# A change to a kernel

A Trainium2 kernel in raw Bass. Each change is traced through the code before it is run; then its result is given, and at the end why.

## The inputs

The reference program's inputs, by name, type and shape:

~~~text
x: float32 [6250, 128]
src: int32 [100000]
dst: int32 [100000]
edge_attr_128: float32 [100000, 128]
edge_attr_16: float32 [100000, 16]
edge_weight: float32 [100000]
L0_gnn_Wm1: float32 [306, 128]
L0_gnn_bm1: float32 [128]
L0_gnn_Wm2: float32 [128, 128]
L0_gnn_bm2: float32 [128]
L0_gnn_Wm3: float32 [128, 128]
L0_gnn_bm3: float32 [128]
L0_gnn_Wu1: float32 [256, 128]
L0_gnn_bu1: float32 [128]
L0_gnn_Wu2: float32 [128, 128]
L0_gnn_bu2: float32 [128]
L0_gnn_Wi1: float32 [128, 128]
L0_gnn_bi1: float32 [128]
L0_gnn_Wi2: float32 [128, 128]
L0_gnn_bi2: float32 [128]
L1_gnn_att_w: float32 [1, 384]
L1_gnn_att_b: float32 [1]
~~~

## The kernel

This version passes the check below. Parts that the changes do not touch are left out, as marked.

~~~python
import math
N, E, H = 6250, 100000, 128
P = 128
NB = 49
NP = NB * P
ME = 512
M = 196
LASTB = E - ME
DUP = M * ME - E
TR = 6400
K = 4
RAD = 50
GRP = 4
W = 78
TOP = NP - W
FULL = NB - 1
NE, NGP, NOD = 8, 6, 4
NRD, NVAL, NQW = 6, 3, 4
NWN, NO2, NPR = 4, 4, 2
NCT, NCO, NCP = 7, 6, 3
RC = H + 3
GROUPS = ((62, 6, 504, 408), (51, 5, 404, 324), (39, 4, 296, 232), (27, 3, 188, 148), (17, 2, 104, 80))
NG = len(GROUPS)
FIRST = [sum(q[0] for q in GROUPS[:i]) for i in range(NG)]
LAST = [sum(q[0] for q in GROUPS[:i + 1]) - 1 for i in range(NG)]
CAP = [q[1] * P for q in GROUPS]
FILL = 4
NCST = 264
STAGE = 9400
def edge0(m):
    return min(m * ME, LASTB)
def group_of(m):
    return next(i for i in range(NG) if m <= LAST[i])
def make_units():
    out = []
    for g, (_, k, _, _) in enumerate(GROUPS):
        nb = min(3, 6 // k)
        out += [(g, b, min(nb, NB - b), 0, k) for b in range(0, NB, nb)]
    return out
def make_nodes():
    done = [min(M, math.ceil(math.sqrt(2 * P * (j + 1) / N) * E / ME) + 2) for j in range(NPAIR - 2)] + [M, M]
    tick = []
    for k in done:
        tick.append(max(k + 8, tick[-1] + 5) if tick else k + 8)
    return done, tick
NPAIR = 25
NDONE, NTICK = make_nodes()
PAIRS = [list(range(2 * j, min(2 * j + 2, NB))) for j in range(NPAIR)]
EARLY = 14
BATCH = ((0, 2 * EARLY), (2 * EARLY, NB))
FIRSTB = NTICK[EARLY - 1] + 5
FIRSTB += FIRSTB + EARLY + 7 in NTICK
R0 = M - 6
LASTT = NTICK[-1] + 5
RL = LASTT - R0
RE = RL - 2
FREE, NFREE = 896, 20
C1 = LAST[0] + 1
NEARLY = C1
NQ, NM = P - W, N // (P - W)
NLK = 4
assert NQ * NM == N and NM < P
def limits():
    low = [2 * P * sum(1 for k in NDONE[:-2] if k <= m) for m in range(M)]
    high = [FREE - W if m < NFREE else 2 * EARLY * P - W if m < NEARLY else TOP for m in range(M)]
    return low, high
UNITS = make_units()
NU = len(UNITS)
N0 = sum(1 for q in UNITS if q[0] == 0)
SKIP = 3
# ... lines 71 to 84 left out
def unit_at(k):
    u = k if k < N0 else k - SKIP if k >= N0 + SKIP else NU
    return u if u < NU else None
UTICK = make_ticks()
def make_fills():
    out = []
    for g, (_, k, mn, mnl) in enumerate(GROUPS):
        for r in range(mn, k * P, 28):
            out.append((g, 0, FULL, r, min(r + 28, k * P)))
        out.append((g, FULL, NB, mnl, k * P))
    return out
FILLS = make_fills()
USED = {"z0": 2, "zx": 1, "z1": 1, "brow": 48, "cst": 16, "risrc": 64, "ridst": 64, "ld": 224, "c0": 1, "c1": 5,
        "b3": 48, "r0": 12, "rt": 8, "r1": 8, "r2": 12, "xt": 13, "xtc": 13, "r3": 8, "bsr": 1, "relrow": 3, "rd": 64, "rb": 1,
        "rel": 2, "flag": 1, "c2": 5, "wt": 2, "c3": 1, "wready": 1, "pp": 13, "pv": 13, "qp": 13, "qv": 13, "tp": 208, "tq": 208,
        "acc0": 2, "lim": 16}
class Eng:
    def __init__(self, e, met=(), base=()):
        self.e, self.met, self.base = e, dict(met), dict(base)
    def wait_ge(self, sem, value):
        if value > 0:
            value += self.base.get(sem.name, 0)
        if self.met.get(sem.name, 0) < value:
            self.e.wait_ge(sem, value)
            self.met[sem.name] = value
class Region:
    def __init__(self, t, size):
        self.t, self.size, self.off = t, size, 0
    def take(self, shape, dt, words):
        assert self.off + words <= self.size
        v = self.t[:, self.off:self.off + words]
        self.off += words
        if dt is not None:
            v = v.bitcast(dt)
        if len(shape) == 2:
            v = v.rearrange("p (a b) -> p a b", a=shape[0])
        if len(shape) == 3:
            v = v.rearrange("p (a b c) -> p a b c", a=shape[0], b=shape[1])
        return v
PRO = ("z0", "zx", "z1", "brow", "cst", "risrc", "ridst", "ld", "c0", "c1", "b3", "r0", "rt", "r1", "r2", "xt", "xtc",
       "r3", "bsr", "relrow", "rd", "rb", "rel", "flag", "c2", "wt", "c3", "wready", "pp", "pv", "qp", "qv", "tp", "tq",
       "acc0", "lim") + tuple(f"pt{i}" for i in range(6))
LAYER = (tuple(f"rb{i}" for i in range(3)) + tuple(f"qw{i}" for i in range(NQW)) + tuple(f"gp{i}" for i in range(NGP))
# ... lines 128 to 130 left out
NODES = ("n0", "nz", "nu", "n1", "nt", "n2", "nr", "n3", "nx", "mvs", "dv", "ac", "chain", "rstd", "xn", "sq", "dots",
         "abt", "abc", "abw")
ROWS = (tuple(f"ea{i}" for i in range(NE)) + tuple(f"sc{i}" for i in range(NE)) + tuple(f"wn{i}" for i in range(NWN))
        + ("odr", "bwp", "dm", "lb", "rp", "acce", "zacc"))
REST = tuple(f"ct{i}" for i in range(NCT)) + ("abb", "coh", "apc", "cpr", "cas", "clg", "csg", "cmm", "cev", "fd", "f0", "f1", "f2", "r",
                                            "f5", "f6", "out")
GENERAL = ("gat", "sc0", "sc1", "sc2", "sc3", "ix", "tz", "wb", "rsq", "rad", "h1p", "h1", "h2p", "h2", "oh", "ohp", "oht", "selp",
           "sel", "rp", "rs", "idx", "ea", "dot", "cnt", "tl", "np", "ht", "z1p", "z1", "u", "ut", "uc", "z2", "r",
           "y", "xy", "hs", "dv", "ac", "chain", "abp", "mkp", "lg", "at", "oha", "smm", "f", "out", "x", "xt", "xtc", "z")
def gnn_kernel(nc, A, out):
# ... lines 141 to 144 left out
    ALU, ACT, AX = mybir.AluOpType, mybir.ActivationFunctionType, mybir.AxisListType
    V, S, T, G, SP = nc.vector, nc.scalar, nc.tensor, nc.gpsimd, nc.sync
    COEFF = -0.5 / (10.0 / 49.0) ** 2
    ctx = ExitStack()
    with ctx:
        def sb(name, shape, dt=f32):
            return ctx.enter_context(nc.sbuf_tensor(name, shape, dt))
        def dr(name, shape, dt=f32):
            return nc.dram_tensor(name, shape, dt, kind="Internal").ap()
        def region(name, size):
            return Region(sb(name, [P, size]), size)
        def take(reg, shape, dt=f32):
            n = 1
            for k in shape:
                n *= k
            return reg.take(shape, None if dt == f32 else dt, n // 2 if dt == bf16 else n)
        s = {n: ctx.enter_context(nc.semaphore(n)) for n in PRO + LAYER + NODES + ROWS + REST}
        g = dict(zip(GENERAL, [s[n] for n in REST] + [s[n] for n in PRO if n in USED and n not in ("ld", "b3", "lim")]))
        banks = [ctx.enter_context(nc.psum_tensor(f"bank{i}", [P, 512], f32)) for i in range(8)]
# ... lines 164 to 236 left out
        SETS = (("s", "src", 0), ("d", "dst", 1))
        SPANS = ((P, 0), (M - P, P))
        def doubled(t):
            return t[:, 0:DUP // P, M - 1], t[0:DUP % P, DUP // P:DUP // P + 1, M - 1]
        LOADED = ((wm3, A["L0_gnn_Wm3"]),
# ... lines 242 to 252 left out
        LASTROWS = ((0, 96), (96, N - FULL * P))
        def prologue_sp(e):
# ... lines 255 to 257 left out
            def index_rows(name, u):
                for e0, n, p0, j in ((0, P, 0, 0), (P * ME, 64, 0, 1), ((P + 64) * ME, 3, 64, 1), (LASTB, 1, 67, 1)):
                    SP.dma_start(rows[p0:p0 + n, u, j, :], A[name][e0:e0 + n * ME].rearrange(
                        "(m e) -> m e", e=ME)).then_inc(s["ri" + name], 16)
# ... lines 262 to 283 left out
                        SP.dma_start(wc[i][64 * i:64 * i + RAD, :], A["L0_gnn_Wm1"][256:256 + RAD, :]).then_inc(s["ld"], 16)
                if 2 <= q < 10:
                    SP.dma_start(*LOADED[q - 2]).then_inc(s["ld"], 16)
                if q == 12:
                    for w in LOADED[8:]:
                        SP.dma_start(*w).then_inc(s["ld"], 16)
            e.wait_ge(s["relrow"], 2)
            for n, m0 in SPANS:
                SP.dma_start(reld[m0:m0 + n, :], relrow[0:n, m0 // P, :]).then_inc(s["rd"], 16)
            for q in range(13):
                nq = min(4, NB - 4 * q)
                e.wait_ge(s["qv"], q + 1)
                SP.dma_start(qtab[4 * q * P:(4 * q + nq) * P, :].rearrange("(i p) f -> p i f", p=P), stq[q][:, 0:nq, :]).then_inc(
                    s["tq"], 16)
                if q == 9:
                    e.wait_ge(s["relrow"], 3)
                    for n, m0 in SPANS:
                        SP.dma_start(srcq[m0:m0 + n, :], qrow[0:n, m0 // P, :]).then_inc(s["rd"], 16)
        LD, RI = 14 * 16, 4 * 16
        PT = 16
        def tables_done(e):
            e.wait_ge(s["tp"], 13 * 16)
            e.wait_ge(s["tq"], 13 * 16)
        def prologue_act(e):
            S.dma_start(cst[:, :], A["consts"][:, 0:NCST]).then_inc(s["cst"], 16)
            e.wait_ge(s["z0"], 1)
            S.copy(sp1[:, 0:1], zerof[:, 0:1])
            for j in range(2):
                S.dma_start(x_sb[:, 12 * j:12 * j + 12, :], A["x"][12 * j * P:(12 * j + 12) * P, :].rearrange(
                    "(b p) f -> p b f", p=P)).then_inc(s[f"pt{j}"], 16)
            for t in range(14):
                q = t
                if q < 13:
                    nq = min(4, NB - 4 * q)
                    e.wait_ge(s["xt"], q + 1)
                    S.copy(xT[:, 4 * q * P:(4 * q + nq) * P], banks[5 + q % 2][:, 0:nq * P]).then_inc(s["xtc"], 1)
                q = t - 1
                if q >= 0:
                    nq = min(4, NB - 4 * q)
                    e.wait_ge(s["pp"], q + 1)
                    S.copy(stp[q][:, 0:nq, :].rearrange("p i f -> p (i f)"), banks[(0, 7)[q % 2]][:, 0:nq * P]).then_inc(s["pv"], 1)
            for q in range(13):
                nq = min(4, NB - 4 * q)
                e.wait_ge(s["qp"], q + 1)
                S.copy(stq[q][:, 0:nq, :].rearrange("p i f -> p (i f)"), banks[1 + q % 4][:, 0:nq * P]).then_inc(s["qv"], 1)
        def prologue_dve(e):
            V.memset(zerof, 0.0).then_inc(s["z0"], 1)
            V.memset(rows[64:128, :, 1, :], 0).then_inc(s["z0"], 1)
            for t, v in ((wc[0][:, :], 0.0), (wc[1][:, :], 0.0), (bias3[:, :, :], 0.0), (bm2r[:, :, :], 0.0),
                         (zerob[:, :], 0.0), (onesb[:, :], 1.0), (ones1, 1.0)):
                V.memset(t, v)
            V.memset(bt[:, :, :], 0.0).then_inc(s["z1"], 1)
            V.memset(x_sb[96:128, FULL, :], 0.0).then_inc(s["zx"], 1)
            e.wait_ge(s["cst"], 16)
            V.tensor_copy(identb[:, :], ident)
            V.tensor_copy(iotab[:, :], iota).then_inc(s["c0"], 1)
            e.wait_ge(s["brow"], 48)
            cur = brow.rearrange("o a f -> o (a f)")
            for k in range(3):
                V.tensor_copy(bpart[0:1, k, :], cur).then_inc(s["c1"], 1)
                if k < 2:
                    e.wait_ge(s["c1"], 2 * k + 1)
                    V.tensor_tensor(bres[0:1, k, :], cur, bpart[0:1, k, :], ALU.subtract).then_inc(s["c1"], 1)
                    e.wait_ge(s["c1"], 2 * k + 2)
                    cur = bres[0:1, k, :]
            nt = 0
            for k, name, u in SETS:
                e.wait_ge(s["ri" + name], RI)
                e.wait_ge(s["r0"], 4 * u)
                V.tensor_single_scalar(rlo, rows[:, u], 127, ALU.bitwise_and).then_inc(s["r0"], 1)
                V.tensor_single_scalar(rhi, rows[:, u], 7, ALU.logical_shift_right).then_inc(s["r0"], 1)
                e.wait_ge(s["r0"], 4 * u + 2)
                e.wait_ge(s["rt"], 4 * u)
                V.tensor_copy(rlf, rlo).then_inc(s["r0"], 1)
                V.tensor_copy(rhf, rhi).then_inc(s["r0"], 1)
                for n, m0 in SPANS:
                    for dstc in (lo[k], hi[k]):
                        e.wait_ge(s["rt"], nt + 1)
                        V.tensor_copy(dstc[:, :, m0:m0 + n], banks[1 + nt % 4][:, :].rearrange(
                            "p (s m) -> p s m", s=4)[:, :, 0:n]).then_inc(s["r1"], 1)
                        nt += 1
            e.wait_ge(s["r1"], 8)
            V.scalar_tensor_tensor(out=mds0, in0=hi["s"][:, :, :], scalar=128.0, in1=lo["s"][:, :, :],
                                   op0=ALU.mult, op1=ALU.add).then_inc(s["r2"], 1)
            V.scalar_tensor_tensor(out=rel[:, :, :], in0=hi["d"][:, :, :], scalar=128.0, in1=lo["d"][:, :, :],
                                   op0=ALU.mult, op1=ALU.add).then_inc(s["r2"], 1)
            e.wait_ge(s["r2"], 1)
            V.tensor_copy(gis[:, :, :], mds0).then_inc(s["r2"], 1)
            e.wait_ge(s["r2"], 3)
            for t in (lo["s"], hi["s"], lo["d"], hi["d"]):
                for v in doubled(t):
                    V.memset(v, -1.0).then_inc(s["r2"], 1)
            V.tensor_scalar(ltb[:, :], iota, pcol, None, ALU.is_gt).then_inc(s["r2"], 1)
            V.tensor_reduce(mn, rows[:, 1], AX.X, ALU.min).then_inc(s["r3"], 1)
            V.tensor_reduce(mx, rows[:, 1], AX.X, ALU.max).then_inc(s["r3"], 1)
            e.wait_ge(s["r3"], 2)
            V.tensor_scalar(bs, mn, float(TOP), None, ALU.min).then_inc(s["r3"], 1)
            e.wait_ge(s["r3"], 3)
            V.tensor_copy(bsr, bs.rearrange("p (a o) -> p a o", o=1).to_broadcast([P, 2, P])).then_inc(s["r3"], 1)
            for j in range(2):
                V.tensor_scalar(relrow[:, j, :], rows[:, 1, j, :], bs[:, j:j + 1], None, ALU.subtract).then_inc(s["relrow"], 1)
            V.tensor_tensor(mx, mx, bs, ALU.subtract).then_inc(s["r3"], 1)
            e.wait_ge(s["r3"], 5)
            V.tensor_scalar(mx, mx, float(W - 1), None, ALU.is_gt).then_inc(s["bsr"], 1)
            ranks_ready(e)
            e.wait_ge(s["rb"], 1)
            V.tensor_tensor(rel[:, :, :], rel[:, :, :], banks[5][:, 0:M].rearrange(
                "p (o m) -> p o m", o=1).to_broadcast([P, 4, M]), ALU.subtract).then_inc(s["r3"], 1)
            e.wait_ge(s["r3"], 6)
            for v in doubled(rel):
                V.memset(v, -1.0).then_inc(s["rel"], 1)
            V.tensor_scalar(okv[0:1, 3 * NG:3 * NG + 1], banks[6][0:1, 256:257], 0.0, None, ALU.is_equal)
            e.wait_ge(s["lim"], 16)
            for j, sign in enumerate((ALU.is_ge, ALU.is_le)):
                V.tensor_tensor(limok[:, j, :], banks[6][0:1, 0:M], lims[:, j, :], sign).then_inc(s["r3"], 1)
            e.wait_ge(s["r3"], 8)
            V.tensor_reduce(okv[0:1, 3 * NG + 1:3 * NG + 3], limok, AX.X, ALU.min)
            V.tensor_copy(baser[0:1, 0:M], banks[6][0:1, 0:M]).then_inc(s["flag"], 1)
            V.tensor_copy(rhf, rows[:, 0]).then_inc(s["r0"], 1)
            e.wait_ge(s["r0"], 9)
            V.tensor_scalar(rlf, rhf, 8389.0, None, ALU.mult).then_inc(s["r0"], 1)
            e.wait_ge(s["r0"], 10)
            V.tensor_copy(rlo, rlf).then_inc(s["r0"], 1)
            e.wait_ge(s["r0"], 11)
            V.tensor_single_scalar(rhi, rlo, 20, ALU.logical_shift_right).then_inc(s["r0"], 1)
            e.wait_ge(s["r0"], 12)
            V.tensor_copy(qrow, rhi).then_inc(s["relrow"], 1)
            e.wait_ge(s["b3"], 48)
            for k in range(4):
                V.tensor_copy(bm2r[0:3, k, :], bias3[0:3, 0, :]).then_inc(s["c2"], 1)
            e.wait_ge(s["ld"], LD)
            V.tensor_copy(bm3r, bcol[:, 0:1].to_broadcast([P, H])).then_inc(s["c2"], 1)
            e.wait_ge(s["wt"], 1)
            V.tensor_copy(wtr, banks[7][:, 0:256].rearrange("p (a f) -> p a f", a=2)).then_inc(s["c3"], 1)
            tiles_ready(e)
            e.wait_ge(s["wt"], 2)
            V.tensor_copy(w31[:, :], banks[7][:, 0:128])
            V.tensor_copy(w21[:, :], banks[7][:, 128:256])
            V.tensor_copy(vbc[:, :], banks[7][:, 256:384])
            V.tensor_tensor(b21[:, :], banks[7][:, 384:385], bcol[:, 2:3], ALU.add).then_inc(s["wready"], 1)
        def prologue_pe(e):
            nt = 0
            e.wait_ge(s["cst"], 16)
            for t in range(14):
                if t in (3, 6):
                    u = t // 6
                    e.wait_ge(s["r0"], 4 * u + 4)
                    for n, m0 in SPANS:
                        for srcr in (rlf, rhf):
                            e.wait_ge(s["r1"], nt - 3)
                            for c in range(4):
                                i = T.transpose(banks[1 + nt % 4][:, c * P:c * P + n], srcr[0:n, m0 // P, c * P:(c + 1) * P],
                                                ident[0:n, 0:n])
                            i.then_inc(s["rt"], 1)
                            nt += 1
                q = t
                if q < 13:
                    e.wait_ge(s[f"pt{q // 3}"], 32 if q == 12 else 16)
                    e.wait_ge(s["zx"], 1)
                    e.wait_ge(s["xtc"], q - 1)
                    for j in range(min(4, NB - 4 * q)):
                        i = T.transpose(banks[5 + q % 2][:, j * P:(j + 1) * P], x_sb[:, 4 * q + j, :], ident)
                    i.then_inc(s["xt"], 1)
                q = t - 1
                if q >= 0:
                    e.wait_ge(s["pt5"], 16)
                    e.wait_ge(s["xtc"], q + 1)
                    e.wait_ge(s["pv"], q - 1)
                    for j in range(min(4, NB - 4 * q)):
                        b = 4 * q + j
                        i = T.matmul(banks[(0, 7)[q % 2]][:, j * P:(j + 1) * P], xT[:, b * P:(b + 1) * P], wm1a[:, 0, :],
                                     start=(j == 0), stop=True, skip_group_check=True)
                    i.then_inc(s["pp"], 1)
            e.wait_ge(s["bsr"], 1)
            e.wait_ge(s["z1"], 1)
            e.wait_ge(s["xtc"], 13)
            for j, (n, _) in enumerate(SPANS):
                T.matmul(banks[5][:, j * P:j * P + n], bsr[:, j, :], ident[:, 0:n], start=(j == 0), stop=True,
                         skip_group_check=True)
                T.matmul(banks[6][0:1, j * P:j * P + n], bs[:, j:j + 1], ident[:, 0:n], start=(j == 0), stop=True,
                         skip_group_check=True)
            for j in range(2):
                i = T.matmul(banks[6][0:1, 256:257], mx[:, j:j + 1], ones1, start=False, stop=(j == 1),
                             skip_group_check=True)
            i.then_inc(s["rb"], 1)
            e.wait_ge(s["r1"], 8)
            for q in range(13):
                if q == 6:
                    e.wait_ge(s["ld"], LD)
                    e.wait_ge(s["pv"], 13)
                    for j, w in enumerate((wm3, wu2)):
                        i = T.transpose(banks[7][:, j * P:(j + 1) * P], w, ident)
                    i.then_inc(s["wt"], 1)
                if q == 10:
                    e.wait_ge(s["c3"], 1)
                    T.matmul(banks[7][:, 0:128], wtr[:, 0, :], wu1[:, 1, :], start=True, stop=True)
                    T.matmul(banks[7][:, 128:256], wtr[:, 1, :], wi1, start=True, stop=True)
                    e.wait_ge(s["c2"], 5)
                    T.matmul(banks[7][:, 256:384], bm3r, wu1[:, 1, :], start=True, stop=True)
                    T.matmul(banks[7][:, 384:385], wi1, bcol[:, 1:2], start=True, stop=True).then_inc(s["wt"], 1)
                e.wait_ge(s["qv"], q - 3)
                for j in range(min(4, NB - 4 * q)):
                    b = 4 * q + j
                    i = T.matmul(banks[1 + q % 4][:, j * P:(j + 1) * P], xT[:, b * P:(b + 1) * P], wm1a[:, 1, :], start=(j == 0),
                                 stop=True, skip_group_check=True)
                i.then_inc(s["qp"], 1)
            e.wait_ge(s["wready"], 1)
        def settled(e):
            e.wait_ge(s["r2"], 12)
            e.wait_ge(s["rel"], 2)
            e.wait_ge(s["flag"], 1)
            e.wait_ge(s["c0"], 1)
            e.wait_ge(s["c2"], 5)
            e.wait_ge(s["wready"], 1)
            e.wait_ge(s["z1"], 1)
            e.wait_ge(s["ld"], LD)
            e.wait_ge(s["b3"], 48)
            e.wait_ge(s["rd"], 64)
            e.wait_ge(s["xt"], 13)
            tables_done(e)
        class Chain:
            def __init__(self, e, sem, n=0):
                self.e, self.sem, self.n = e, sem, n
            def then(self, i):
                i.then_inc(self.sem, 1)
                self.n += 1
                self.e.wait_ge(self.sem, self.n)
        def rstd_act(e, x, kd, o, c0=0, c1=NB):
            e.wait_ge(x["dv"], kd + 1)
            S.activation(o[:, c0:c1], o[:, c0:c1], ACT.Sqrt).then_inc(x["ac"], 1)
        def rstd_start(x, o, c0=0, c1=NB):
            V.tensor_scalar(o[:, c0:c1], mv[:, c0:c1, 1], 1e-5, None, ALU.add).then_inc(x["dv"], 1)
        def rstd_end(e, x, c, ka, o, c0=0, c1=NB):
            e.wait_ge(x["ac"], ka + 1)
            c.then(V.reciprocal(o[:, c0:c1], o[:, c0:c1]))
        def rstd_dve(e, x, c, ka, o):
            rstd_start(x, o)
            rstd_end(e, x, c, ka, o)
        def log_scale_root(e, x, kd, c0=0, c1=NB):
            e.wait_ge(x["dv"], kd + 1)
            S.activation(nb[2][:, c0:c1], nb[1][:, c0:c1], ACT.Sqrt).then_inc(x["ac"], 1)
        def log_scale_logs(e, x, kd, c0=0, c1=NB):
            e.wait_ge(x["dv"], kd + 2)
            S.activation(nb[5][:, c0:c1], nb[4][:, c0:c1], ACT.Ln, bias=1.0)
            S.activation(nb[6][:, c0:c1], nb[4][:, c0:c1], ACT.Ln, scale=-1.0, bias=1.0).then_inc(x["ac"], 1)
        def log_scale_act(e, x, kd):
            log_scale_root(e, x, kd)
            log_scale_logs(e, x, kd)
        def log_scale_first(x, c0=0, c1=NB):
            V.tensor_scalar(nb[1][:, c0:c1], nb[1][:, c0:c1], 1e-30, None, ALU.max).then_inc(x["dv"], 1)
        def log_scale_second(e, x, ka, c0=0, c1=NB):
            e.wait_ge(x["ac"], ka + 1)
            V.tensor_scalar(nb[4][:, c0:c1], nb[2][:, c0:c1], 0.9999998807907104, None, ALU.min).then_inc(x["dv"], 1)
        def log_scale_last(e, x, c, ka, split, c0=0, c1=NB):
            n1, n2, n3, n4, n5, n6 = (nb[k][:, c0:c1] for k in range(1, 7))
            e.wait_ge(x["ac"], ka + 2)
            c.then(V.tensor_tensor(n5, n5, n6, ALU.subtract))
            c.then(V.reciprocal(n6, n2))
            c.then(V.scalar_tensor_tensor(out=n3, in0=n5, scalar=0.5, in1=n6, op0=ALU.mult, op1=ALU.mult))
            c.then(V.tensor_tensor(n5, n4, n4, ALU.mult))
            c.then(V.tensor_scalar(n6, n5, 1 / 9, 1 / 7, ALU.mult, ALU.add))
            for k in (1 / 5, 1 / 3, 1.0):
                c.then(V.tensor_tensor(n6, n6, n5, ALU.mult))
                c.then(V.tensor_scalar(n6, n6, k, None, ALU.add))
            c.then(V.tensor_scalar(n5, n4, 0.0625, None, ALU.is_lt))
            c.then(V.tensor_tensor(n6, n6, n3, ALU.subtract))
            c.then(V.tensor_tensor(n6, n6, n5, ALU.mult))
            c.then(V.tensor_tensor(n3, n3, n6, ALU.add))
            for j in range(2):
                v = ab[j][:, c0:c1]
                c.then(V.tensor_tensor(v, v, n3, ALU.mult))
                for k in range(3 if split else 0):
                    c.then(V.tensor_copy(abp[:, j, k, c0:c1], v))
                    if k < 2:
                        c.then(V.tensor_tensor(v, v, abp[:, j, k, c0:c1], ALU.subtract))
        def log_scale_dve(e, x, c, ka, split):
            log_scale_first(x)
            log_scale_second(e, x, ka)
            log_scale_last(e, x, c, ka, split)
        def image_scale_act(e, x, kd, ka, c0=0, c1=NB):
            e.wait_ge(x["dv"], kd + 1)
            S.activation(nb[2][:, c0:c1], nb[1][:, c0:c1], ACT.Sqrt).then_inc(x["ac"], 1)
            e.wait_ge(x["ac"], ka + 1)
            S.activation(nb[4][:, c0:c1], nb[2][:, c0:c1], ACT.Tanh).then_inc(x["ac"], 1)
        def image_scale_first(x, c0=0, c1=NB):
            V.tensor_scalar(nb[1][:, c0:c1], nb[1][:, c0:c1], 1e-30, None, ALU.max).then_inc(x["dv"], 1)
        def image_scale_last(e, x, c, ka, c0=0, c1=NB):
            n2, n4, n5 = (nb[k][:, c0:c1] for k in (2, 4, 5))
            e.wait_ge(x["ac"], ka + 2)
            c.then(V.reciprocal(n5, n2))
            c.then(V.tensor_tensor(n5, n5, n4, ALU.mult))
            c.then(V.tensor_scalar(n4, n4, 1e-15, None, ALU.max))
            c.then(V.reciprocal(n4, n4))
            c.then(V.tensor_scalar(n4, n4, 0.996, 1.0, ALU.mult, ALU.min))
            c.then(V.tensor_tensor(n5, n5, n4, ALU.mult))
        def image_scale_dve(e, x, c, ka):
            image_scale_first(x)
            image_scale_last(e, x, c, ka)
        iotap, attp = banks[0][:, 0:P], banks[0][:, P:2 * P]
        abp0, rlocp, rsump = banks[0][:, 2 * P:3 * P], banks[0][:, 2 * P:2 * P + NB], banks[0][:, 2 * P + 52:2 * P + 56]
        bwinp = banks[0][:, 3 * P:3 * P + W]
        rx.off = rt.off = ring.off = 0
        ra.off = NB * (H + 2) + FREE
        gp = [take(ra, [4, H]) for _ in range(NGP)]
        rad = [take(ra, [ME]) for _ in range(4)]
        ohd = [take(ring, [4, W]) for _ in range(NOD)]
        qw = [take(ring, [H]) for _ in range(NQW)]
        rad += [take(ring, [ME]) for _ in range(NRD - 4)]
        ohl = [take(ring, [4, P], bf16) for _ in range(2)]
        ohh = [take(ring, [4, NB + 1], bf16) for _ in range(2)]
        ohs = [take(ring, [4, NB + 1], bf16) for _ in range(3)]
        hsum = [take(ring, [NB + 1], bf16) for _ in range(3)]
        rb = [take(ring, [4, P], bf16) for _ in range(3)]
        h1 = [take(ring, [ME]) for _ in range(2)]
        val = [take(ring, [4, H]) for _ in range(NVAL)]
        rtmp = take(ring, [4, NB])
        rtot = take(ring, [NB])
        gmm = take(ring, [3])
        drow, drow0 = take(ring, [4]), take(ring, [4])
        nu, nt_, nz, nr = [take(ring, [2, H]) for _ in range(4)]
        sqj, dotj = [[take(ring, [H]) for _ in range(2)] for _ in range(2)]
        abr = take(ring, [H])
        dearly = abr[:, 0:4 * RE].rearrange("p (s i) -> p s i", s=4)
        abq = take(ring, [H])
        rest0 = ring.off
        assert 13 * 4 * H + 8 * M + 1 <= rest0 <= STAGE
        od2 = [take(ring, [4, W]) for _ in range(NO2)]
        prod = [take(ring, [4, H + W]) for _ in range(NPR)]
        bwin = [take(ring, [W]) for _ in range(NWN)]
        row = [take(ring, [4, RC]) for _ in range(NE)]
        assert ring.off >= STAGE + 13 * 4 * H
        pat = take(ring, [FILL * RC])
        lgs = [take(ring, [4]) for _ in range(2)]
        TICKS = range(-6, LASTT)
        ZBLOCKS = [(b, min(b + 7, NB)) for b in range(FREE // P, NB, 7)]
        ZACC = 16 * len(ZBLOCKS)
        def chunk(t, lag):
            return t - lag if 0 <= t - lag < M else None
        def small_bank(t):
            return banks[(3, 7)[t % 2]]
        def small_done(e, t):
            e.wait_ge(s["w"], min(M, t - 7))
            e.wait_ge(s["rk"], min(M, t - 1))
            e.wait_ge(s["rp"], min(M, t - 1 - R0))
        def small_free(e, t):
            e.wait_ge(s["acch"], min(M, t - 8))
            e.wait_ge(s["tot"], min(M, t - 2))
            e.wait_ge(s["cnt"], min(M, t - 2))
            e.wait_ge(s["acce"], min(M, t - R0 - 2))
        def pair_at(t, k):
            for j in range(NPAIR):
                if NTICK[j] + k == t:
                    return j, PAIRS[j], len(PAIRS[j])
            return None, None, None
        def window(eng, m):
            return eng.value_load(baser[0:1, m:m + 1], min_val=0, max_val=TOP)
        def radial_load(e, q, wb, sem):
            for half in range(2):
                for c in range(2):
                    e0 = edge0(q * GRP + half * 2 + c)
                    SP.dma_start(wb[64 * half:64 * half + 64, c, :], A["edge_weight"][e0:e0 + ME].rearrange(
                        "(o e) -> o e", o=1).to_broadcast([64, ME])).then_inc(sem, 16)
        def duo_at(t, ahead):
            q, r = divmod(t + ahead, 2)
            return (2 * q, 2 * q + 1) if r == 0 and 0 <= q < M // 2 else ()
        def dist_load(e, i):
            e0 = edge0(i)
            SP.dma_start(rad[i % NRD][64:128, :], A["edge_weight"][e0:e0 + ME].rearrange("(o e) -> o e", o=1).to_broadcast(
                [64, ME])).then_inc(s[f"wb{i % 4}"], 16)
        def radial_exp(rd, wb):
            return S.activation(rd, wb, ACT.Exp, scale=COEFF)
        NBATCH = [(c1 - c0 + 1) // 2 for c0, c1 in BATCH]
        TBATCH = (FIRSTB, LASTT)
        def batch_at(t):
            for u in range(2):
                c0, c1 = BATCH[u]
                k = t - TBATCH[u]
                if 0 <= k < NBATCH[u] + 9:
                    return u, c0, c1, k
            return None, None, None, None
        def blocks_of(u, k):
            c0, c1 = BATCH[u]
            return range(c0 + 2 * k, min(c0 + 2 * k + 2, c1)) if 0 <= k < NBATCH[u] else ()
        def batch_act(e, t):
            u, c0, c1, k = batch_at(t)
            if u is None:
                return
            n = NBATCH[u]
            if k == 0:
                rstd_act(e, s, 3 * u, nb[0], c0, c1)
            for b in blocks_of(u, k - 2):
                e.wait_ge(s["rstd"], u + 1)
                S.activation(x_sb[:, b, :], x_sb[:, b, :], ACT.Identity, scale=nb[0][:, b:b + 1],
                             bias=nb[2][:, b:b + 1]).then_inc(s["xn"], 1)
            for b in blocks_of(u, k - 3):
                e.wait_ge(s["xn"], b + 1)
                e.wait_ge(s["sq"], b - 1)
                S.activation(sqj[b % 2], x_sb[:, b, :], ACT.Square, accum_out=nb[1][:, b:b + 1]).then_inc(s["sq"], 1)
            if k == n + 4:
                log_scale_root(e, s, 3 * u + 1, c0, c1)
            if k == n + 5:
                log_scale_logs(e, s, 3 * u + 1, c0, c1)
# ... lines 686 to 718 left out
        def batch_pe(e, t):
            u, c0, c1, k = batch_at(t)
            if u is not None and k == NBATCH[u] + 7:
                e.wait_ge(s["chain"], (u + 1) * (1 + CHLOG) + u * CHTAB)
                for n, lag in (("nz", 1), ("nt", 2), ("nr", 3), ("nx", 4)):
                    e.wait_ge(s[n], sum(1 for j in range(NPAIR) if NTICK[j] + lag <= t))
                e.wait_ge(s["h1"], M if u else 0)
                for j in range(2):
                    i = T.transpose(banks[(4, 1)[u]][0:c1 - c0, j * P:(j + 1) * P], ab[j][:, c0:c1], ident)
                i.then_inc(s["abt"], 1)
        CHLOG, CHTAB = 17, 1
        def tables_read(e, t):
            e.wait_ge(s["abc"], 1 if t > FIRSTB + NBATCH[0] + 7 else 0)
        def batch_sp(e, t):
            u, c0, c1, k = batch_at(t)
            if u is not None and k == NBATCH[u] + 8:
                e.wait_ge(s["abc"], u + 1)
                if u == 0:
                    SP.dma_start(btab.rearrange("(b f) -> b f", f=P)[c0:c1, :], abq[0:c1 - c0, :]).then_inc(s["abw"], 16)
                SP.dma_start(bval.rearrange("(b f) -> b f", f=P)[c0:c1, :], abq[0:c1 - c0, :]).then_inc(s["abw"], 16)
                SP.dma_start(atab.rearrange("(b f) -> b f", f=P)[c0:c1, :], abr[0:c1 - c0, :]).then_inc(s["abw"], 16)
        lk = {"oht": s["otd"], "prd": s["h1p"], "dot": s["h1"]}
        def look(e, name, i):
            if i >= C1:
                e.wait_ge(lk[name], M + i - C1 + 1)
        def row_load(e, i):
            e0 = edge0(i)
            if i >= NE:
                e.wait_ge(s[f"sc{i % NE}"], 64 * (i // NE))
                e.wait_ge(s["rp"], i - NE + 1)
            SP.dma_start(row[i % NE][:, :, 0:H], A["edge_attr_128"][e0:e0 + ME, :].rearrange(
                "(s p) f -> p s f", p=P)).then_inc(s[f"ea{i % NE}"], 16)
        def window_load(e, i):
            e.wait_ge(s["abw"], 48)
            e.wait_ge(s["dm"], i - NWN + 1)
            SP.dma_start(bwin[i % NWN], btab[bass.ds(window(SP, i), W)].rearrange("(o w) -> o w", o=1).to_broadcast(
                [P, W])).then_inc(s[f"wn{i % NWN}"], 16)
        def rows_loaded(e, i):
            for j in range(NE):
                if i >= j:
                    e.wait_ge(s[f"ea{j}"], 16 * ((i - j) // NE + 1))
        def windows_loaded(e, i):
            for j in range(NWN):
                e.wait_ge(s[f"wn{j}"], 16 * ((i - j) // NWN + 1))
        def slots_done(e, i):
            for j in range(NE):
                if i >= j:
                    e.wait_ge(s[f"sc{j}"], 64 * ((i - j) // NE + 1))
        def rows_sp(e, r):
            if 0 <= r + 3 < M:
                row_load(e, r + 3)
            if 0 <= r + 3 < C1:
                window_load(e, r + 3)
        def rows_pool(e, i):
            e.wait_ge(s["idx"], i + 1)
            e.wait_ge(s["idxe"], 4)
            e.wait_ge(s["zf"], 16 * len(FILLS))
            e.wait_ge(s["lb"], i + 1)
            for n in range(4):
                G.indirect_dma_start(
                    out=gtab[group_of(i)][:, :], out_offset=bass.IndirectOffsetOnAxis(ap=idx[:, n, i:i + 1], axis=0),
                    in_=row[i % NE][:, n, :], in_offset=None).then_inc(s[f"sc{i % NE}"], 16)
# ... lines 781 to 797 left out
        def row_bank(i):
            return small_bank(R0 + i + 1) if i < RL - 1 else banks[(3, 7, 4)[i % 3]]
        def rows_read(e, r):
            i = r - 2 if r - 2 < RL - 1 else r - 3
            if 0 <= i < M and not (i == RL - 2 and r == RL + 1):
                if i < RL - 1:
                    small_done(e, R0 + r)
                e.wait_ge(s["rp"], i + 1)
                if i >= NFREE:
                    e.wait_ge(s["zacc"], ZACC)
                e.wait_ge(s["zacch"], 1)
                e.wait_ge(s["acce"], i)
                v = acce[:, bass.ds(window(V, i), W)]
                V.tensor_tensor(v, v, row_bank(i)[:, 256:256 + W], ALU.add).then_inc(s["acce"], 1)
# ... lines 812 to 1212 left out
        RTICKS = range(RL, M + 6)
        PARTS = ((0, 24), (24, NB))
        OWN = (6, 8, 9, 11)
        def unit(u):
            g, b0, nb, k0, nk = UNITS[u]
            return g, b0, nb, k0, nk, nb * nk
        def loaded(u):
            return sum(32 if v < N0 else 16 for v in range(u % NCT, u + 1, NCT))
        TAB = RL + NBATCH[1] + 9
        def look_loaded(e, i):
            e.wait_ge(s[f"pt{i % NLK}"], PT + 48 * ((i - C1 - (i - C1) % NLK) // NLK + 1))
        def rest_sp(e):
            def unit_load(u):
                g, b0, nb, k0, nk, nt = unit(u)
                slots_done(e, LAST[g])
                e.wait_ge(s["abw"], 80)
                e.wait_ge(s["cmm"], u - NCT + 1)
                v = gtab[g][0:NB * CAP[g], :].rearrange("(b p k) f -> p b (k f)", b=NB, p=P)
                SP.dma_start(ct[u % NCT][:, 0:nt, :].rearrange("p (b k) f -> p b (k f)", b=nb),
                             v[:, b0:b0 + nb, k0 * RC:(k0 + nk) * RC]).then_inc(s[f"ct{u % NCT}"], 16)
                if u < N0:
                    SP.dma_start(arow[u % NCT], atab[b0 * P:(b0 + 1) * P].rearrange("(o f) -> o f", o=1).to_broadcast([P, P])).then_inc(
                        s[f"ct{u % NCT}"], 16)
            def look_load(i):
                j = i % NLK
                e.wait_ge(s["pat"], 3)
                e.wait_ge(s["abw"], 80)
                look(e, "prd", i - NLK)
                for to, frm in ((lkr[j][0:NQ, :], srcq[i:i + 1, :].to_broadcast([NQ, ME])),
                                (lkr[j][NQ:P, :], reld[i:i + 1, :].to_broadcast([W, ME])),
                                (tw[j][NQ:P, NM:NM + 1], bval[bass.ds(window(SP, i), W)].rearrange("(w o) -> w o", o=1))):
                    SP.dma_start(to, frm).then_inc(s[f"pt{j}"], 16)
# ... lines 1245 to 1270 left out
        def rest_pool(e):
            for i in range(RE, M):
                rows_pool(e, i)
# ... lines 1274 to 1390 left out
            def image(h):
                c0, c1 = PARTS[h]
                image_scale_last(e, s, c, 6 + 2 * h, c0, c1)
                for b in range(c0, c1):
                    k = V.scalar_tensor_tensor(out=x_sb[:, b, :], in0=sup[:, b, :], scalar=nb[5][:, b:b + 1], in1=x_sb[:, b, :],
                                               op0=ALU.mult, op1=ALU.add)
                k.then_inc(s["f2"], 1)
            def moments(h):
                c0, c1 = PARTS[h]
                e.wait_ge(s["f2"], 2 * h + 1)
                for b in range(c0, c1):
                    k = V.bn_stats(sup[:, b, 0:6], x_sb[:, b, :])
                k.then_inc(s["f2"], 1)
                e.wait_ge(s["f2"], 2 * h + 2)
                for b in range(c0, c1):
                    k = V.bn_aggr(mv[:, b, :], sup[:, b, 0:6])
                c.then(k)
                rstd_start(s, nb[0], c0, c1)
            def norm_scale(h):
                c0, c1 = PARTS[h]
                rstd_end(e, s, c, 10 + h, nb[0], c0, c1)
                V.scalar_tensor_tensor(out=nb[2][:, c0:c1], in0=mv[:, c0:c1, 0], scalar=-1.0, in1=nb[0][:, c0:c1], op0=ALU.mult,
                                       op1=ALU.mult).then_inc(s["r"], 1)
# ... lines 1414 to 1476 left out
        ZEROS = [(i, j) for i in range(K) for j in range(5)]
        def table_zeros(k, i, j):
            v = tabs[k][i].rearrange("(p r) c -> p r c", p=P)[:, j * 10:(j + 1) * 10, :]
            return SP.dma_start(v, zerof.rearrange("p (o f) -> p o f", o=1).to_broadcast([P, 10, H]))
        SCAT = [("h", "d", m) for m in range(M)] + [(k, k, m) for m in range(M) for k in "sd"]
        HOTS = [(k, m) for _, k, m in SCAT] + [(k, m) for m in range(M) for k in "ds"]
        NS, NH = len(SCAT), len(HOTS)
        def early_done(e):
            slots_done(e, RE - 1)
            rows_loaded(e, RL + 2)
            windows_loaded(e, RL + 2)
            e.wait_ge(s["rp"], RL - 1)
            e.wait_ge(s["acce"], RL - 2)
            e.wait_ge(s["lb"], RL)
            e.wait_ge(s["odr"], RL)
            e.wait_ge(s["abw"], 48)
            e.wait_ge(s["zacc"], ZACC)
            e.wait_ge(s["mvs"], 2 * NB)
            e.wait_ge(s["zf"], 16 * len(FILLS))
        LOADS = [("h", b) for b in range(NB)] + [(k, b) for b in range(NB) for k in "sd"]
# ... lines 1497 to 1550 left out
            def hot(j):
                e.wait_ge(g["ohp"], j + 1)
                S.copy(goht, banks[3][:, :].bitcast(bf16).rearrange("p (a e) -> p a e", a=8)).then_inc(g["oht"], 1)
            def scatter(j):
                e.wait_ge(g["selp"], j + 1)
                S.activation(gsel[:, :, :].rearrange("p s e -> p (s e)"), banks[4][:, :], ACT.Relu, bias=-1.0).then_inc(
                    g["sel"], 1)
                e.wait_ge(g["rp"], j + 1)
                for n in range(4):
                    e.wait_ge(g[f"sc{n}"], 16 * j)
                S.copy(grs[:, :, :].rearrange("p s f -> p (s f)"), banks[5][:, :]).then_inc(g["rs"], 1)
# ... lines 1562 to 1612 left out
            def hot(j, done, count):
                k, m = HOTS[j]
                e.wait_ge(g["ohp"], j)
                if count:
                    e.wait_ge(done, count)
                for n in range(4):
                    V.tensor_scalar(gohl[:, n, :], iotab[:, :], lo[k][:, n, m:m + 1], None, ALU.is_equal)
                    i = V.tensor_scalar(gohh[:, n, :], iotab[:, :], hi[k][:, n, m:m + 1], None, ALU.is_equal)
                i.then_inc(g["oh"], 1)
            def scatter(j):
                _, k, m = SCAT[j]
                e.wait_ge(g["rp"], j + 1)
                V.scalar_tensor_tensor(out=gidf[:, :], in0=banks[6][:, 0:4], scalar=thr, in1=gmds[k][:, :, m], op0=ALU.is_lt,
                                       op1=ALU.mult).then_inc(g["idx"], 1)
                e.wait_ge(g["idx"], 2 * j + 1)
                for n in range(4):
                    e.wait_ge(g[f"sc{n}"], 16 * j)
                V.tensor_scalar(gidx[:, :], gidf[:, :], dummy, None, ALU.add).then_inc(g["idx"], 1)
# ... lines 1631 to 1658 left out
            def norm(b):
                return V.tensor_scalar(x_sb[:, b, :], x_sb[:, b, :], mv[:, b, 0:1], nb[0][:, b:b + 1], ALU.subtract, ALU.mult)
# ... lines 1661 to 1716 left out
            def hot(j):
                e.wait_ge(g["oh"], j + 1)
                e.wait_ge(g["oht"], j)
                bk = banks[3][:, :].bitcast(bf16).rearrange("p (a e) -> p a e", a=8)
                for n in range(4):
                    T.transpose(bk[:, n, :], gohl[:, n, :], identb[:, :])
                    i = T.transpose(bk[:, 4 + n, :], gohh[:, n, :], identb[:, :])
                i.then_inc(g["ohp"], 1)
# ... lines 1725 to 1812 left out
        def body(e, prologue, layer, rest, general):
            e1 = Eng(e)
            prologue(e1)
            layer(e1)
            e1.wait_ge(s["ok"], 1)
            ok = e.value_load(okr[0:1, 0:1], min_val=0, max_val=1)
            with e.If(ok == 1):
                rest(Eng(e, e1.met))
            with e.Else():
                general(Eng(e, {n: v for n, v in e1.met.items() if n not in USED}, USED))
        block = ctx.enter_context(nc.Block())
        @block.sync
        def _(e):
            body(e, prologue_sp, layer_sp, rest_sp, general_sp)
        @block.gpsimd
        def _(e):
            body(e, lambda e: None, layer_pool, rest_pool, general_pool)
        @block.scalar
        def _(e):
            body(e, prologue_act, layer_act, rest_act, general_act)
        @block.vector
        def _(e):
            body(e, prologue_dve, layer_dve, rest_dve, general_dve)
        @block.tensor
        def _(e):
            body(e, prologue_pe, layer_pe, rest_pe, general_pe)
_INS = ['x', 'src', 'dst', 'edge_attr_128', 'edge_weight', 'L0_gnn_Wm1', 'L0_gnn_bm1', 'L0_gnn_Wm2', 'L0_gnn_bm2',
# ... lines 1840 to 1860 left out
def kernel(**inputs):
# ... lines 1862 to 1867 left out
    for name in _INS + ["consts"]:
        a = consts() if name == "consts" else _np.ascontiguousarray(inputs[name])
        arrays[f"in_{name}"] = a
        args[name] = nc.dram_tensor(f"in_{name}", a.shape, _mybir.dt.from_np(a.dtype), kind="ExternalInput").ap()
    out = nc.dram_tensor("out_0", (6250, 128), _mybir.dt.float32, kind="ExternalOutput").ap()
# ... lines 1873 to 1876 left out
~~~

## The check

Each version is built for the chip and then run in the instruction-level simulator with its race detector on. The run must end, and the outputs must be finite and agree with the reference within bounds. A version can fail by a data race, a semaphore race, a deadlock, NaN or inf, wrong values, a read of memory that it has not written, or a refusal by the build. The simulator fills memory that was never written with NaN and refuses most reads of bytes that still belong to an earlier tile.

## Change 1, to the kernel above

~~~diff
--- before.py
+++ after.py
@@ -481,7 +481,7 @@
                     e.wait_ge(s["c2"], 5)
                     T.matmul(banks[7][:, 256:384], bm3r, wu1[:, 1, :], start=True, stop=True)
                     T.matmul(banks[7][:, 384:385], wi1, bcol[:, 1:2], start=True, stop=True).then_inc(s["wt"], 1)
-                e.wait_ge(s["qv"], q - 3)
+                e.wait_ge(s["qv"], q)
                 for j in range(min(4, NB - 4 * q)):
                     b = 4 * q + j
                     i = T.matmul(banks[1 + q % 4][:, j * P:(j + 1) * P], xT[:, b * P:(b + 1) * P], wm1a[:, 1, :], start=(j == 0),
~~~

### Trace

1. The diff has one hunk, in the `for q in range(13)` loop of `prologue_pe`. `e.wait_ge(s["qv"], q - 3)` becomes `e.wait_ge(s["qv"], q)`. It touches semaphore `qv` on the TensorE queue, and indirectly banks 1 to 4, which hold the `qp` products, and `stq[q]`. No operand, shape, buffer or increment changes.

2. Producers and consumers of the two semaphores. PE ends each trip with `i.then_inc(s["qp"], 1)`. ACT runs `e.wait_ge(s["qp"], q + 1)`, then `S.copy(stq[q]..., banks[1 + q % 4]...).then_inc(s["qv"], 1)`. SP waits `e.wait_ge(s["qv"], q + 1)` before storing `stq[q]`. In the printed lines `qv` is raised only by those 13 ACT copies, so its final value is 13, which agrees with `"qv": 13` in `USED`.

3. Can the new wait ask for a count that never comes? First trips: at q=0 the value is 0. `Eng.wait_ge` emits only if `met < value`, and 0 < 0 is false, so nothing is emitted. At q=1 PE waits for `qv` 1. ACT's copy 0 needs `qp` 1, which PE's trip 0 raises on its last matmul. At q=2, `qv` 2 needs copy 1, which needs `qp` 2 from trip 1.

4. Middle and last trips. At q=6 PE first waits `ld` at LD and `pv` 13, then transposes into bank 7 and raises `wt`, then waits `qv` 6. Copy 5 needs `qp` 6, raised by trip 5, already issued. At q=12 PE waits `qv` 12, and copy 11 needs `qp` 12, raised by trip 11. Every demand points at an earlier PE instruction, so the PE to ACT pair forms no cycle.

5. Could ACT be held before its q loop by something PE does only later? ACT's earlier loop waits `xt` up to 13 and `pp` up to 13. PE raises both in its first loop of 14 trips, before the changed loop. The remaining printed ACT waits there are `z0`, raised by DVE's first memset, and `cst`, a DMA. Inside the q loop, `qp` is the only wait, and no wait on the `tq` store stands before the copies. This closes the suspicion of a loop through SP.

6. Could a stalled PE starve DVE, which PE needs at q=10? PE waits `c3` 1 and `c2` 5 there. DVE raises `c3` after `wt` 1, which PE raised at q=6, and `c2` needs `b3` and `ld` loads. Before that DVE needs `rb`, raised before the PE loop starts. `ranks_ready`, `tiles_ready` and part of `prologue_sp` are left out, so their waits are not guessed. PE's added waits are met by ACT alone, so DVE's progress does not enter them.

7. SP at q=9 waits `relrow` 3 after `qv` 10. `relrow` 3 comes from DVE after `r0` 12. SP sits downstream of ACT here, and neither an ACT copy nor PE's loop waits on what SP does from here on, so a slow SP at this wait cannot block `qv`.

8. Is bank reuse still covered? Trip 4 rewrites bank 1, last read by copy 0. The old value was 1 and the new one is 4, which includes copy 0. Trip 12 also rewrites bank 1, read by copy 8, and needs `qv` 9; the new wait gives 12. The transposed indices in banks 1 to 4 were read by DVE under `r1`, and `e.wait_ge(s["r1"], 8)` before the loop covers that. The Trainium skill's PSUM page makes two engines in one bank and quadrant an error; here ACT's copies 0 to q-1 are all finished before trip q writes, so overlap shrinks.

9. Could the count be met by the wrong increments? ACT is a strict FIFO engine and each copy carries its own completion increment, so `qv` at q means copies 0 to q-1. There is no DMA increment on `qv` and no clear in the printed lines.

10. Does the higher remembered value skip a later wait wrongly? PE's `met["qv"]` ends at 12 instead of 9. Both are true lower bounds. In the `general` branch names in `USED` are dropped from `met` and get their value in `USED` as base, 13 for `qv`, so its waits do not inherit 12.

11. Accumulation flags are untouched: `start=(j == 0)` clears the bank's bits once and the later columns of the trip overwrite. Values therefore stay the same.

12. Weighing: the change only strengthens a wait and costs overlap between PE and ACT. The riskiest point is the tightened handshake, closed by ACT's `e.wait_ge(s["qp"], q + 1)`, which the preceding PE trip always satisfies. The forecast is a pass with slower prologue.

Verdict before the run: it passes the check (chance of passing: 97 in 100).

### Result

The version passed the check. It also gave the right result on a Trainium2 chip.

## Why change 1 passed

A near version failed with a semaphore race:

~~~text
SemaphoreRace: PE (I-79397) waits for semaphore $133 tq >= 16, which can be met by SP (I-120) (incremented it to 16) and also by SP (I-122) (incremented it to 32): on hardware the wait may pass after either.
~~~

From that version to this one:

~~~diff
--- before.py
+++ after.py
@@ -482,6 +482,5 @@
                     T.matmul(banks[7][:, 256:384], bm3r, wu1[:, 1, :], start=True, stop=True)
                     T.matmul(banks[7][:, 384:385], wi1, bcol[:, 1:2], start=True, stop=True).then_inc(s["wt"], 1)
-                e.wait_ge(s["qv"], q - 3)
-                e.wait_ge(s["tq"], 16 * (q - 1))
+                e.wait_ge(s["qv"], q)
                 for j in range(min(4, NB - 4 * q)):
                     b = 4 * q + j
~~~

The risky place is the PE/ACT handshake over banks 1 to 4. At trip q, PE now waits for `qv` at q. ACT's copy q-1 raises it to q after its own wait for `qp` at q, which PE's trip q-1, issued earlier, meets, so no cycle forms. Copy q needs `qp` q+1, which PE raises only after this wait. The count therefore stands at exactly q when the wait passes, and each value has one source on an in-order engine. Bank reuse needs only q - 3, so it stays covered.

The near version kept `q - 3` and added `e.wait_ge(s["tq"], 16 * (q - 1))`. At q=2 that asks for 16, while SP needs only `qv` 1 and `qv` 2 to issue stores 0 and 1. Both can be in flight on `tq`. The message says so: `tq >= 16` can be met by I-120 or I-122. Those ids are likely stores 0 and 1, as it gives no trip numbers.

The deciding rule is in the message and in the Trainium skill's DMA page: two DMAs in flight on one semaphore can fill a count together. The passing version has no PE wait on `tq` in this loop. The chip run also gave the right result.

The trace in hindsight. The forecast was right. Steps 3, 4 and 9 decided it: each `qv` value comes from an ACT copy whose `qp` was raised one trip earlier, and only ACT's copies increment `qv`. Step 5 is false where it lists as ACT waits "`z0`, raised by DVE's first memset, and `cst`, a DMA": `prologue_act` issues the `cst` load and increments that semaphore; it never waits on it. Its conclusion stands. Recounting step 8 agrees: trip 4 needs 1 and gets 4, trip 12 needs 9 and gets 12. Step 6 left `ranks_ready`, `tiles_ready` and part of `prologue_sp` open; the result shows that no deadlock arose there. Step 12's cost in overlap and a slower prologue was not measured.

To carry over. When a wait in a ring of PSUM banks is tightened, check that the awaited count rests on the previous trip or an earlier one and that every further increment is ordered after the wait or after the increments that the wait counts; a count from DMAs sharing one semaphore fails the second test when the next DMA's increment is ordered after neither.
